# A change to a kernel

A Trainium2 kernel in raw Bass for eight cores. Each change is traced through the code before it is run; then its result is given, and at the end why.

## The inputs

From the reference program:

~~~python
kernel_name = 'mk_sandwich_d1_jaxref_r8_7ac624'
~~~

The reference program's inputs, by name, type and shape, before any split over the cores:

~~~text
L0_attn_hidden_states: float32 [4, 256, 512]
L0_attn_Wq: float32 [4096, 512]
L0_attn_Wk_down: float32 [256, 512]
L0_attn_Wv_down: float32 [256, 512]
L0_attn_Wk_up: float32 [1024, 256]
L0_attn_Wv_up: float32 [1024, 256]
L0_attn_Wo: float32 [512, 4096]
L0_ffn_gate_w: float32 [16, 512]
L0_ffn_w_gate_up: float32 [16, 256, 512]
L0_ffn_w_down: float32 [16, 512, 128]
L0_ffn_shared_w_gate_up: float32 [1024, 512]
L0_ffn_shared_w_down: float32 [512, 512]
~~~

## The kernel

This version passes the check below. Parts that the changes do not touch are left out, as marked.

~~~python
from contextlib import ExitStack
import concourse.bass as bass
from concourse import mybir
ALU = mybir.AluOpType
ACT = mybir.ActivationFunctionType
AX_X = mybir.AxisListType.X
F32 = mybir.dt.float32
F32R = mybir.dt.float32r
P = 128
EPS = 1e-5
MASKED = -1e30
N_CORES = 8
B, S, HID = 4, 256, 512
OWN, BLOCK = 128, 64
CH = HID // P
NG, HPG, D = 8, 4, 128
LAT = 64
UPC = 2
KT = S // P
EARLY, LATE = slice(0, P), slice(P, P + S)
NE, INTER, SHARED = 16, 128, 512
N_SHARED_PAIRS = SHARED // INTER // 2
PAIRS = N_SHARED_PAIRS + NE // 2
QUARTER = 512
RAW_SLOTS, CUT_SLOTS = 6, 5
PROJECTED = [((), ())] * 2 + [((i,), (i,)) for i in range(NG - 4)] + [((NG - 4,), (NG - 4, NG - 3)), ((NG - 2,), (NG - 2,))]
def weight_stream():
    stream = [("q", 0), ("lat", 0), ("q", 1), ("k", 0), ("v", 0)]
    for i in range(NG):
        stream += [("o", j) for j in PROJECTED[i][0] + PROJECTED[i][1]]
        if i + 2 < NG:
            stream.append(("q", i + 2))
    stream += [("o", NG - 1), ("gu", 0)]
    for u in range(PAIRS):
        if u + 1 < PAIRS:
            stream.append(("gu", u + 1))
        if u >= 1:
            stream.append(("dn", u - 1))
    stream.append(("dn", PAIRS - 1))
    return list(dict.fromkeys(stream))
STREAM = weight_stream()
AT = {what: c for c, what in enumerate(STREAM)}
def quarters(c):
    return 2 if STREAM[c][0] == "dn" else 4
BY_QUARTERS = 2
def piece_quarters(c):
    return 1 if c < BY_QUARTERS else 2
WHOLE = ("k", "v")
CUT = [c for c, (what, _) in enumerate(STREAM) if what not in WHOLE]
RING_AT = {c: n for n, c in enumerate(CUT)}
PIECES = [(c, q) for c in CUT for q in range(0, quarters(c), piece_quarters(c))]
PIECE_AT = {(c, q + j): n for n, (c, q) in enumerate(PIECES) for j in range(piece_quarters(c))}
def pieces_to(what):
    return sum(c <= AT[what] for c, _ in PIECES)
TO_CUT = [("q", i + 3) for i in range(NG - 3)] + [("o", NG - 3), ("o", NG - 1), ("gu", 0)]
FFN_TO_CUT = [("gu", 3)] + [("dn", u) for u in range(1, PAIRS - 2)] + [("dn", PAIRS - 1)] * 2
WARM_START, WARM_FIRST, WARM_MIDDLE = 9, 15, 11
def build_program(nc, x, mask_in, w_q, w_lat, w_k, w_v, w_o, w_gate, w_gu, w_dn, out):
    dram = {"q": w_q, "o": w_o, "gu": w_gu, "dn": w_dn, "lat": w_lat, "k": w_k, "v": w_v}
    with ExitStack() as top:
        def sem(name):
            return top.enter_context(nc.semaphore(name))
        stages = []
        def allocators(stack):
            stages.append(stack)
            def tensor(name, shape, dt=F32):
                return stack.enter_context(nc.sbuf_tensor(name, shape, dt))
            return tensor, lambda name, shape: (tensor(f"{name}_hi", shape, F32R), tensor(f"{name}_lo", shape, F32R))
        def free():
            stages.pop().close()
        def fp(t):
            return t.bitcast(F32)
        psS = top.enter_context(nc.psum_tensor("psS", [P, 2, 512], F32))
        psT = top.enter_context(nc.psum_tensor("psT", [P, 2, 512], F32))
        psO = top.enter_context(nc.psum_tensor("psO", [P, 512], F32))
        psQ = top.enter_context(nc.psum_tensor("psQ", [P, 512], F32))
        psX = top.enter_context(nc.psum_tensor("psX", [P, 512], F32))
        psW = top.enter_context(nc.psum_tensor("psW", [P, 512], F32))
# ... lines 79 to 83 left out
        bank_hid = [psT[:, 0, 0:2 * OWN], psT[:, 1, 0:2 * OWN]]
        bank_y = [psO[:, 0:HID // 2], psQ[:, 0:HID // 2]]
        bank_x1 = [psX[:, 0:2 * P], psQ[:, 0:2 * P]]
        bank_logits = psW[:, 0:NE]
        sb, cut_pair = allocators(top)
        raw = [sb(f"raw{i}", [P, 4 * QUARTER]) for i in range(RAW_SLOTS)]
        cut_hi, cut_lo = zip(*[cut_pair(f"cut{i}", [P, 4 * QUARTER]) for i in range(CUT_SLOTS)])
        ident = sb("ident", [P, P])
        neg_half = sb("neg_half", [P, 1])
        waiter = sb("waiter", [P, 2])
        mask = sb("mask", [P, P + S])
        x_own, xn_own = sb("x_own", [P, HID]), sb("xn_own", [P, HID])
        xT_hi, xT_lo = cut_pair("xT", [P, CH, S])
        bn = sb("bn", [P, 5, 12])
        mean_var = sb("mean_var", [P, 5, 2])
        veps = sb("veps", [P, 5])
        rstd = sb("rstd", [P, 5])
        q_sb = sb("q_sb", [P, HPG * D])
        q_turned = sb("q_turned", [P, 2, HPG, BLOCK])
        smax, nmax = sb("smax", [P, 4]), sb("nmax", [P, 4])
        rsum, rinv = sb("rsum", [P, 4]), sb("rinv", [P, 4])
        w_g = sb("w_g", [P, CH, NE])
        rank = sb("rank", [P, NE])
        gate_p, left, first, second = (sb(n, [P, NE]) for n in ("gate_p", "left", "first", "second"))
        comb = sb("comb", [P, NE])
        top1, top2, low_rank = (sb(n, [P, 1]) for n in ("top1", "top2", "low_rank"))
        tmax, tsum, tinv = (sb(n, [P, 1]) for n in ("tmax", "tsum", "tinv"))
        sb, cut_pair = allocators(ExitStack())
        lat = sb("lat", [P, 2, 2 * UPC, S])[:, :, 0:UPC, :]
        x_other, xn_other = sb("x_other", [P, HID]), sb("xn_other", [P, HID])
        free()
        sb, cut_pair = allocators(ExitStack())
        o_cut = {slot: cut_pair(f"o{slot}", [P, HPG, OWN]) for slot in (1, 2, 0)}
        o_hi, o_lo = zip(*[o_cut[slot] for slot in range(3)])
        pT_hi, pT_lo = cut_pair("pT", [P, 3 * 2 * P])
        probs = sb("probs", [P, 2, P + S])
        k_t = sb("k_t", [P, NG, S])
        v_hi, v_lo = cut_pair("v", [P, KT, NG * D])
        free()
        sb, cut_pair = allocators(ExitStack())
        x1 = sb("x1", [P, HID])
        x1T = sb("x1T", [P, CH, OWN])
        y_mid = sb("y_mid", [P, HID])
        silu = sb("silu", [P, 2, 2 * INTER])
        hid = sb("hid", [P, 2, 2 * INTER])
        hid_hi, hid_lo = cut_pair("hid", [P, 2, 2 * OWN])
        free()
        x_in, xn = (x_own, x_other), (xn_own, xn_other)
        x_landed = [sem(f"x_landed{i}") for i in range(2)]
        mask_landed = sem("mask_landed")
        gate_landed = sem("gate_landed")
        first_landed = [[sem(f"first_landed{c}_{q}") for q in range(4)] for c in range(BY_QUARTERS)]
        raw_landed = [sem(f"raw_landed{i}") for i in range(RAW_SLOTS)]
        out_stored = sem("out_stored")
        const_step, consts_ready = sem("const_step"), sem("consts_ready")
        hi_done, cut_done = sem("hi_done"), sem("cut_done")
        stat_step, veps_done, rstd_done = sem("stat_step"), sem("veps_done"), sem("rstd_done")
        normed = sem("normed")
        turn_mm, xT_hi_done, xT_lo_done = sem("turn_mm"), sem("xT_hi_done"), sem("xT_lo_done")
        lat_mm, lat_even_done, lat_odd_done = sem("lat_mm"), sem("lat_even_done"), sem("lat_odd_done")
        k_mm, k_done = sem("k_mm"), sem("k_done")
        v_mm, v_hi_done, v_lo_done = sem("v_mm"), sem("v_hi_done"), sem("v_lo_done")
        q_mm, q_sb_done, qT_mm = sem("q_mm"), sem("q_sb_done"), sem("qT_mm")
        q_done = sem("q_done")
        score_mm, score_max, nmax_done = sem("score_mm"), sem("score_max"), sem("nmax_done")
        exp_done, rinv_done, prob_done = sem("exp_done"), sem("rinv_done"), sem("prob_done")
        pT_mm, pT_hi_done, pT_lo_done = sem("pT_mm"), sem("pT_hi_done"), sem("pT_lo_done")
        o_mm, o_hi_done, o_lo_done = sem("o_mm"), sem("o_hi_done"), sem("o_lo_done")
        w_mm = sem("w_mm")
        x_centred, a_centred = sem("x_centred"), sem("a_centred")
        x1_added, x1_shifted = sem("x1_added"), sem("x1_shifted")
        x1T_done, router_mm, router_exp, router_step = sem("x1T_done"), sem("router_mm"), sem("router_exp"), sem("router_step")
        gu_mm, silu_done, hid_done = sem("gu_mm"), sem("silu_done"), sem("hid_done")
        hT_mm, hid_hi_done, hid_lo_done = sem("hT_mm"), sem("hid_hi_done"), sem("hid_lo_done")
        d_mm, y_half = sem("d_mm"), sem("y_half")
        y_centred, y_added = sem("y_centred"), sem("y_added")
        def landed(c, q):
            if c < len(first_landed):
                return first_landed[c][q], 16
            slot = c % RAW_SLOTS
            return raw_landed[slot], 16 * (c // RAW_SLOTS + (slot >= len(first_landed)))
        def used_up(c):
            what, i = STREAM[c]
            return {"q": (q_mm, i + 1), "lat": (lat_mm, 4), "k": (k_mm, NG), "v": (v_mm, 4), "o": (w_mm, i + 1),
                    "gu": (gu_mm, i + 1), "dn": (d_mm, i + 1)}[what]
        def is_cut(c, q):
            return cut_done, PIECE_AT[c, q] + 1
        def raw_piece(c, q):
            return raw[c % RAW_SLOTS][:, q * QUARTER:(q + piece_quarters(c)) * QUARTER]
        def cut_piece(slots, c, q):
            return slots[RING_AT[c] % CUT_SLOTS][:, q * QUARTER:(q + piece_quarters(c)) * QUARTER]
        def lat_view(bank, e):
            return bank[LAT * e:LAT * e + LAT, 0:S].rearrange("p (t a c r) -> p r a c t", a=2, c=UPC, r=2)
        X0, X1, A, R, Y = range(5)
        STAT_STEPS = 2
        block = top.enter_context(nc.Block())
        @block.sync
        def _(sp):
            def chunk(c):
                before = c - RAW_SLOTS
                if before >= 0 and STREAM[before][0] in WHOLE:
                    sp.wait_ge(*used_up(before))
                elif before >= 0:
                    sp.wait_ge(cut_done, sum(k <= before for k, _ in PIECES))
                what, i = STREAM[c]
                cols = quarters(c) * QUARTER
                slot = c % RAW_SLOTS
                sp.dma_start(raw[slot][:, 0:cols], dram[what][i]).then_inc(raw_landed[slot], 16)
            sp.dma_start(x_in[0][:], x[0:P]).then_inc(x_landed[0], 16)
            for c in range(len(first_landed)):
                for q in range(4):
                    at = slice(q * QUARTER, (q + 1) * QUARTER)
                    sp.dma_start(raw[c][:, at], dram[STREAM[c][0]][0][:, at]).then_inc(first_landed[c][q], 16)
                    if c == 0 and q == 0:
                        sp.dma_start(x_in[1][:], x[P:2 * P]).then_inc(x_landed[1], 16)
            for c in range(len(first_landed), len(STREAM)):
                chunk(c)
                if c == AT["k", 0]:
                    sp.dma_start(mask[:], mask_in).then_inc(mask_landed, 16)
                if c == RAW_SLOTS:
                    sp.dma_start(w_g[:], w_gate.rearrange("p (c e) -> p c e", c=CH)).then_inc(gate_landed, 16)
            sp.wait_ge(y_added, 1)
            sp.dma_start(out[:, 0:HID // 2], xn[0][:, 0:HID // 2]).then_inc(out_stored, 16)
            sp.wait_ge(out_stored, 32)
        @block.gpsimd
        def _(pool):
            nc.gpsimd.memset(ident[:], 0.0).then_inc(const_step, 1)
            nc.gpsimd.memset(neg_half[:], -0.5).then_inc(const_step, 1)
            pool.wait_ge(const_step, 2)
            nc.gpsimd.affine_select(out=ident[:], in_=ident[:], compare_op=ALU.not_equal, fill=1.0, base=0,
                                    pattern=[[-1, P]], channel_multiplier=1).then_inc(consts_ready, 1)
            def deviation(row):
                pool.wait_ge(veps_done, row + 1)
                nc.gpsimd.tensor_tensor(rstd[:, row:row + 1], veps[:, row:row + 1], neg_half[:],
                                        ALU.pow).then_inc(rstd_done, 1)
            for row in (X0, X1, A, R, Y):
                deviation(row)
        @block.tensor
        def _(pe):
            def three(dst, hi_l, lo_l, hi_r, lo_r, start, stop):
                nc.tensor.matmul(dst, hi_l, hi_r, start=start, stop=False)
                nc.tensor.matmul(dst, hi_l, lo_r, start=False, stop=False)
                return nc.tensor.matmul(dst, lo_l, hi_r, start=False, stop=stop)
            def three_each(dst, pairs, low_ready, start, stop):
                for n, (hi_l, _, (hi_r, lo_r)) in enumerate(pairs):
                    nc.tensor.matmul(dst, hi_l, hi_r, start=start and n == 0, stop=False)
                    nc.tensor.matmul(dst, hi_l, lo_r, start=False, stop=False)
                pe.wait_ge(*low_ready)
                for n, (_, lo_l, (hi_r, _)) in enumerate(pairs):
                    mm = nc.tensor.matmul(dst, lo_l, hi_r, start=False, stop=stop and n == len(pairs) - 1)
                return mm
            def weights(c, cols):
                pe.wait_ge(*is_cut(c, cols.start // QUARTER))
                slot = RING_AT[c] % CUT_SLOTS
                return cut_hi[slot][:, cols], cut_lo[slot][:, cols]
            def whole(c, cols):
                pe.wait_ge(*landed(c, 0))
                return raw[c % RAW_SLOTS][:, cols]
            def keep_warm(n):
                for _ in range(n):
                    nc.tensor.matmul(psX[:, 0:P], ident[:], ident[:], start=True, stop=True)
            def turn_x(t):
                for c in range(CH):
                    if t == 0 and c % 2 == 0:
                        pe.wait_ge(normed, 1 + c // 2)
                    if t == 1 and c == 0:
                        pe.wait_ge(normed, 3)
                    mm = nc.tensor.transpose(bank_x[t][:, c * P:(c + 1) * P], xn[t][:, c * P:(c + 1) * P], ident[:])
                mm.then_inc(turn_mm, 1)
            def queries(g, chs=range(CH)):
                if g:
                    pe.wait_ge(q_sb_done, g)
                if g in (2, 3):
                    pe.wait_ge(k_done, 2 * g + 2)
                pe.wait_ge(xT_hi_done, 1)
                for c in chs:
                    term = (xT_hi[:, c, 0:OWN], xT_lo[:, c, 0:OWN],
                            weights(AT["q", g], slice(c * QUARTER, (c + 1) * QUARTER)))
                    mm = three_each(psQ[:], [term], (xT_lo_done, 1), c == 0, c == CH - 1)
                    if c == CH - 1:
                        mm.then_inc(q_mm, 1)
            def turn_queries(g):
                pe.wait_ge(q_sb_done, g + 1)
                if g:
                    pe.wait_ge(q_done, g)
                for h in range(HPG):
                    mm = nc.tensor.transpose(psX[:, h * P:(h + 1) * P], q_sb[:, h * D:(h + 1) * D], ident[:])
                mm.then_inc(qT_mm, 1)
            def latents():
                pe.wait_ge(xT_lo_done, 2)
                for c, j in [(c, j) for js in ((0, 1), (2, 3)) for c in range(CH) for j in js]:
                    hi, lo = weights(AT["lat", 0], slice(c * QUARTER + j * P, c * QUARTER + (j + 1) * P))
                    mm = three(bank_lat[j][:, 0:S], hi, lo, xT_hi[:, c, :], xT_lo[:, c, :], c == 0, c == CH - 1)
                    if c == CH - 1:
                        mm.then_inc(lat_mm, 1)
            def latents_ready():
                pe.wait_ge(lat_even_done, 8)
                pe.wait_ge(lat_odd_done, 8)
            def keys(g, bank):
                for c in range(UPC):
                    at = c * NG * D + g * D
                    mm = nc.tensor.matmul(bank, whole(AT["k", 0], slice(at, at + D)), lat[:, 0, c, :],
                                          start=c == 0, stop=c == UPC - 1)
                mm.then_inc(k_mm, 1)
            def early_keys(g):
                latents_ready()
                if g >= 2:
                    pe.wait_ge(k_done, g - 1)
                keys(g, bank_k[g % 2][:, 0:S])
            def late_keys(g):
                pe.wait_ge(q_sb_done, g // 2)
                for j in range(2):
                    keys(g + j, psQ[:, j * S:(j + 1) * S])
            def values(n):
                t, half = n % 2, n // 2
                if n >= 2:
                    pe.wait_ge(v_lo_done, n)
                for c in range(UPC):
                    at = c * NG * D + half * QUARTER
                    mm = nc.tensor.matmul(bank_v[n], lat[:, 1, c, t * P:(t + 1) * P],
                                          whole(AT["v", 0], slice(at, at + QUARTER)), start=c == 0, stop=c == UPC - 1)
                mm.then_inc(v_mm, 1)
            def scores(g):
                pe.wait_ge(q_done, g + 1)
                pe.wait_ge(k_done, g + 1)
                if g:
                    pe.wait_ge(score_max, 4 * g)
                for pair in range(2):
                    heads = slice(2 * pair, 2 * pair + 2)
                    nc.tensor.matmul(psS[:, pair, EARLY], q_turned[:, 0, heads, :], k_t[:, g, 0:P], start=True, stop=True)
                    nc.tensor.matmul(psS[:, pair, LATE], q_turned[:, 1, heads, :], k_t[:, g, :], start=True,
                                     stop=True).then_inc(score_mm, 1)
            def turn_probs(g):
                pe.wait_ge(prob_done, 4 * g + 4)
                if g:
                    pe.wait_ge(pT_lo_done, g)
                else:
                    pe.wait_ge(k_done, 4)
                for pair in range(2):
                    to = pair * P
                    nc.tensor.transpose(psT[:, 0, to:to + P], probs[:, pair, 0:P], ident[:])
                    nc.tensor.transpose(psT[:, 0, 2 * P + to:3 * P + to], probs[:, pair, P:2 * P], ident[:])
                    mm = nc.tensor.transpose(psT[:, 1, to:to + P], probs[:, pair, 2 * P:3 * P], ident[:])
                mm.then_inc(pT_mm, 1)
            def attend(g):
# ... lines 329 to 331 left out
                if g % 4 == 0:
                    pe.wait_ge(v_lo_done, 2 * (g // 4) + 2)
                at = slice(g * D, (g + 1) * D)
                tiles = ((psO[:], slice(0, 4 * P)), (psO[:, 2 * P:4 * P], slice(4 * P, 6 * P)))
                for t, (dst, cols) in enumerate(tiles):
                    nc.tensor.matmul(dst, v_hi[:, t, at], pT_hi[:, cols], start=t == 0, stop=False)
                    nc.tensor.matmul(dst, v_lo[:, t, at], pT_hi[:, cols], start=False, stop=False)
                pe.wait_ge(pT_lo_done, g + 1)
                for t, (dst, cols) in enumerate(tiles):
                    mm = nc.tensor.matmul(dst, v_hi[:, t, at], pT_lo[:, cols], start=False, stop=t == 1)
                mm.then_inc(o_mm, 1)
            def project(g, heads):
                pe.wait_ge(o_hi_done, g + 1)
                if g == 0:
                    pe.wait_ge(v_lo_done, 4)
                mm = three_each(psW[:], [(o_hi[g % 3][:, h, :], o_lo[g % 3][:, h, :],
                                          weights(AT["o", g], slice(h * QUARTER, (h + 1) * QUARTER))) for h in heads],
                                (o_lo_done, g + 1), g == 0 and 0 in heads, g == NG - 1 and HPG - 1 in heads)
                if HPG - 1 in heads:
                    mm.then_inc(w_mm, 1)
            pe.wait_ge(consts_ready, 1)
            keep_warm(WARM_START)
# ... lines 354 to 389 left out
            def turn_x1():
                for c in range(CH):
                    if c % 2 == 0:
                        pe.wait_ge(x1_added, 1 + c // 2)
                    mm = nc.tensor.transpose(bank_x1[c // 2][:, c % 2 * P:(c % 2 + 1) * P], x1[:, c * P:(c + 1) * P],
                                             ident[:])
                    if c % 2:
                        mm.then_inc(turn_mm, 1)
            def gate_up(u, chs):
                pe.wait_ge(xT_hi_done, 3 + chs[-1] // 2)
                if u >= 2:
                    pe.wait_ge(hid_done, u - 1)
                for cs in (chs,) if u == 0 else [(c,) for c in chs]:
                    terms = [(xT_hi[:, c, 0:OWN], xT_lo[:, c, 0:OWN],
                              weights(AT["gu", u], slice(c * QUARTER, (c + 1) * QUARTER))) for c in cs]
                    mm = three_each(bank_gu[u % 2], terms, (xT_lo_done, 3 + cs[-1] // 2), 0 in cs, CH - 1 in cs)
                if CH - 1 in chs:
                    mm.then_inc(gu_mm, 1)
            def logits():
                pe.wait_ge(x1T_done, 2)
                pe.wait_ge(gate_landed, 16)
                for c in range(CH):
                    mm = nc.tensor.matmul(bank_logits, x1T[:, c, :], w_g[:, c, :], start=c == 0, stop=c == CH - 1)
                mm.then_inc(router_mm, 1)
            def turn_hidden(u):
                pe.wait_ge(hid_done, u + 1)
                if u >= 2:
                    pe.wait_ge(hid_lo_done, u - 1)
                for j in range(2):
                    mm = nc.tensor.transpose(bank_hid[u % 2][:, j * OWN:(j + 1) * OWN],
                                             hid[:, u % 2, j * INTER:(j + 1) * INTER], ident[:])
                mm.then_inc(hT_mm, 1)
            def down(u):
                pe.wait_ge(hid_hi_done, u + 1)
                ats = [slice(j * OWN, (j + 1) * OWN) for j in range(2)]
                for half in range(2):
                    cols = [slice(j * QUARTER + half * HID // 2, j * QUARTER + (half + 1) * HID // 2) for j in range(2)]
                    terms = [(hid_hi[:, u % 2, ats[j]], hid_lo[:, u % 2, ats[j]], weights(AT["dn", u], cols[j]))
                             for j in range(2)]
                    mm = three_each(bank_y[half], terms, (hid_lo_done, u + 1), u == 0, u == PAIRS - 1)
                    if half == 0 and u == PAIRS - 1:
                        mm.then_inc(y_half, 1)
                mm.then_inc(d_mm, 1)
# ... lines 433 to 444 left out
        def _(dve):
            n_cut, n_stat = [0], [0]
            def cut(n):
                for c, q in PIECES[n_cut[0]:n_cut[0] + n]:
                    n_cut[0] += 1
                    dve.wait_ge(hi_done, n_cut[0])
                    nc.vector.tensor_tensor(cut_piece(cut_lo, c, q), raw_piece(c, q), fp(cut_piece(cut_hi, c, q)),
                                            ALU.subtract).then_inc(cut_done, 1)
            def stats(row, src):
                nc.vector.bn_stats(bn[:, row, 0:6], src).then_inc(stat_step, 1)
                moments(row, bn[:, row, 0:6])
            def moments(row, parts):
                n_stat[0] += STAT_STEPS
                dve.wait_ge(stat_step, n_stat[0] - 1)
                nc.vector.bn_aggr(mean_var[:, row, :], parts).then_inc(stat_step, 1)
                dve.wait_ge(stat_step, n_stat[0])
                nc.vector.tensor_scalar(veps[:, row:row + 1], mean_var[:, row, 1:2], EPS, None,
                                        ALU.add).then_inc(veps_done, 1)
            def normalise(dst, src, row, parts):
                dve.wait_ge(rstd_done, row + 1)
                for part in range(parts):
                    at = slice(part * HID // parts, (part + 1) * HID // parts)
                    nc.vector.tensor_scalar(dst[:, at], src[:, at], mean_var[:, row, 0:1], rstd[:, row:row + 1],
                                            ALU.subtract, ALU.mult).then_inc(normed, 1)
            def low(done_hi, count, dst, src, hi, done, by=1):
                dve.wait_ge(done_hi, count)
                nc.vector.tensor_tensor(dst, src, fp(hi), ALU.subtract).then_inc(done, by)
            def xT_low(t):
                at = slice(t * P, (t + 1) * P)
                low(xT_hi_done, t + 1, xT_lo[:, :, at], bank_x[t].rearrange("p (c q) -> p c q", c=CH),
                    xT_hi[:, :, at], xT_lo_done)
            def odd_latents(j):
                dve.wait_ge(lat_mm, j + 1)
                src, head = lat_view(bank_lat[j], 1), 2 * j + 1
                for r in range(2):
                    nc.vector.tensor_copy(lat[LAT * r:LAT * r + LAT, :, :, head * 32:head * 32 + 32],
                                          src[:, r]).then_inc(lat_odd_done, 1)
            def v_low(n):
                at = slice(n // 2 * QUARTER, (n // 2 + 1) * QUARTER)
                low(v_hi_done, n + 1, v_lo[:, n % 2, at], bank_v[n], v_hi[:, n % 2, at], v_lo_done)
            def o_low(g):
                low(o_hi_done, g + 1, o_lo[g % 3][:].rearrange("p h (e q) -> p h e q", e=2),
                    psO[:].rearrange("p (e h q) -> p h e q", e=2, h=HPG),
                    o_hi[g % 3][:].rearrange("p h (e q) -> p h e q", e=2), o_lo_done)
            def row_max(g):
                for pair in range(2):
                    dve.wait_ge(score_mm, 2 * g + pair + 1)
                    nc.vector.memset(waiter[:, pair:pair + 1], 0.0)
                    for k, cols in enumerate((EARLY, LATE)):
                        i = 2 * pair + k
                        nc.vector.tensor_tensor_reduce(
                            out=probs[:, pair, cols], in0=psS[:, pair, cols], in1=mask[:, cols], scale=float(D) ** -0.5,
                            scalar=-3e38, op0=ALU.add, op1=ALU.max, accum_out=smax[:, i:i + 1]).then_inc(score_max, 1)
                dve.wait_ge(score_max, 4 * g + 4)
                nc.vector.tensor_scalar(nmax[:], smax[:], -1.0, None, ALU.mult).then_inc(nmax_done, 1)
            def normalise_probs(g):
                dve.wait_ge(exp_done, 4 * g + 4)
                nc.vector.reciprocal(rinv[:], rsum[:]).then_inc(rinv_done, 1)
                dve.wait_ge(rinv_done, g + 1)
                for i in range(4):
                    p = probs[:, i // 2, (EARLY, LATE)[i % 2]]
                    nc.vector.tensor_scalar(p, p, rinv[:, i:i + 1], None, ALU.mult).then_inc(prob_done, 1)
            def pT_low(g):
                low(pT_hi_done, g + 1, pT_lo[:], psT[:].rearrange("p a b -> p (a b)")[:, 0:6 * P], pT_hi[:], pT_lo_done)
# ... lines 509 to 511 left out
            stats(X0, x_in[0][:])
            normalise(xn[0], x_in[0], X0, 2)
            xT_low(0)
            cut(1)
            dve.wait_ge(x_landed[1], 16)
            stats(X1, x_in[1][:])
            cut(1)
            normalise(xn[1], x_in[1], X1, 1)
            cut(2)
            xT_low(1)
            nc.vector.tensor_scalar(x_in[0][:], x_in[0][:], mean_var[:, X0, 0:1], None,
                                    ALU.subtract).then_inc(x_centred, 1)
            cut(pieces_to(("lat", 0)) - n_cut[0])
            odd_latents(0)
            odd_latents(1)
            cut(pieces_to(("q", 1)) - n_cut[0])
            odd_latents(2)
            odd_latents(3)
# ... lines 530 to 532 left out
            v_low(0)
            cut(1)
            v_low(1)
            cut(1)
            for i in range(NG):
                todo = pieces_to(TO_CUT[i]) - n_cut[0]
                pT_low(i)
                if i + 1 < NG:
                    row_max(i + 1)
                cut(min(2, todo))
                if i + 1 < NG:
                    normalise_probs(i + 1)
                o_low(i)
                if i < 2:
                    v_low(i + 2)
                cut(todo - min(2, todo))
            cut(2)
            n_router = [NE]
            def then(ins):
                n_router[0] += 1
                ins.then_inc(router_step, 1)
                dve.wait_ge(router_step, n_router[0])
            dve.wait_ge(w_mm, NG)
            stats(A, psW[:])
            nc.vector.tensor_scalar(y_mid[:], psW[:], mean_var[:, A, 0:1], None, ALU.subtract).then_inc(a_centred, 1)
            dve.wait_ge(x_centred, 1)
            dve.wait_ge(a_centred, 1)
            dve.wait_ge(rstd_done, A + 1)
            for half in range(2):
                at = slice(half * HID // 2, (half + 1) * HID // 2)
                nc.vector.scalar_tensor_tensor(out=x1[:, at], in0=y_mid[:, at], scalar=rstd[:, A:A + 1],
                                               in1=x_in[0][:, at], op0=ALU.mult, op1=ALU.add).then_inc(x1_added, 1)
            dve.wait_ge(x1_added, 2)
            stats(R, x1[:])
            for half in range(2):
                cs = slice(2 * half, 2 * half + 2)
                low(xT_hi_done, 3 + half, xT_lo[:, cs, 0:OWN],
                    bank_x1[half].rearrange("p (c q) -> p c q", c=2), xT_hi[:, cs, 0:OWN], xT_lo_done)
            cut(3)
            def route():
                dve.wait_ge(router_mm, 1)
                then(nc.vector.tensor_reduce(tmax[:], bank_logits, AX_X, ALU.max))
                then(nc.vector.tensor_scalar(gate_p[:], bank_logits, tmax[:], None, ALU.subtract))
                dve.wait_ge(router_exp, 1)
                then(nc.vector.tensor_reduce(tsum[:], gate_p[:], AX_X, ALU.add))
                then(nc.vector.reciprocal(tinv[:], tsum[:]))
                then(nc.vector.tensor_scalar(gate_p[:], gate_p[:], tinv[:], None, ALU.mult))
            def choose(best, chosen, among):
                then(nc.vector.tensor_reduce(best[:], among[:], AX_X, ALU.max))
                then(nc.vector.scalar_tensor_tensor(out=chosen[:], in0=among[:], scalar=best[:], in1=rank[:],
                                                    op0=ALU.is_equal, op1=ALU.mult))
                then(nc.vector.tensor_reduce(low_rank[:], chosen[:], AX_X, ALU.max))
                then(nc.vector.tensor_scalar(chosen[:], rank[:], low_rank[:], None, ALU.is_equal))
            def combine():
                then(nc.vector.tensor_tensor(tsum[:], top1[:], top2[:], ALU.add))
                then(nc.vector.reciprocal(tinv[:], tsum[:]))
                then(nc.vector.tensor_tensor(tinv[:], tinv[:], rstd[:, R:R + 1], ALU.mult))
                then(nc.vector.tensor_tensor(first[:], first[:], second[:], ALU.add))
                then(nc.vector.scalar_tensor_tensor(out=comb[:], in0=first[:], scalar=tinv[:], in1=gate_p[:],
                                                    op0=ALU.mult, op1=ALU.mult))
            def hidden(u):
# ... lines 594 to 597 left out
                if u < N_SHARED_PAIRS:
                    nc.vector.scalar_tensor_tensor(
                        out=hid[:, u % 2, :], in0=silu[:, u % 2, :], scalar=rstd[:, R:R + 1],
                        in1=gate_up[:, 2 * INTER:4 * INTER], op0=ALU.mult, op1=ALU.mult).then_inc(hid_done, 1)
                    return
                for j in range(2):
                    e = 2 * (u - N_SHARED_PAIRS) + j
                    at = slice(j * INTER, (j + 1) * INTER)
                    last = nc.vector.scalar_tensor_tensor(
                        out=hid[:, u % 2, at], in0=silu[:, u % 2, at], scalar=comb[:, e:e + 1],
                        in1=gate_up[:, (2 + j) * INTER:(3 + j) * INTER], op0=ALU.mult, op1=ALU.mult)
                last.then_inc(hid_done, 1)
            def hidden_low(u):
                low(hid_hi_done, u + 1, hid_lo[:, u % 2, :], bank_hid[u % 2], hid_hi[:, u % 2, :], hid_lo_done)
            dve.wait_ge(rstd_done, R + 1)
            route()
            nc.vector.tensor_scalar(x1[:], x1[:], mean_var[:, X0, 0:1], None, ALU.add).then_inc(x1_shifted, 1)
            for u in range(PAIRS):
                todo = pieces_to(FFN_TO_CUT[u]) - n_cut[0]
                if u < PAIRS - 1:
                    hidden(u)
                ahead = todo if u >= PAIRS - 2 else (todo + 1) // 2
                cut(ahead)
                if u == PAIRS - 2:
                    hidden(u + 1)
# ... lines 623 to 625 left out
                if u == N_SHARED_PAIRS - 1:
# ... lines 627 to 630 left out
                    todo = ahead
                cut(todo - ahead)
            dve.wait_ge(y_half, 1)
            nc.vector.bn_stats(bn[:, Y, 0:6], bank_y[0])
# ... lines 635 to 637 left out
            for half in range(2):
                at = slice(half * HID // 2, (half + 1) * HID // 2)
                nc.vector.tensor_scalar(y_mid[:, at], bank_y[half], mean_var[:, Y, 0:1], None,
                                        ALU.subtract).then_inc(y_centred, 1)
            dve.wait_ge(x1_shifted, 1)
            dve.wait_ge(rstd_done, Y + 1)
            for half in range(2):
                at = slice(half * HID // 2, (half + 1) * HID // 2)
                dve.wait_ge(y_centred, half + 1)
                nc.vector.scalar_tensor_tensor(out=xn[0][:, at], in0=y_mid[:, at], scalar=rstd[:, Y:Y + 1], in1=x1[:, at],
                                               op0=ALU.mult, op1=ALU.add).then_inc(y_added, 1)
        @block.scalar
        def _(act):
            n_cut = [0]
            def copy(dst, src):
                return nc.scalar.activation(dst, src, ACT.Copy)
            def cut(n):
                for c, q in PIECES[n_cut[0]:n_cut[0] + n]:
                    n_cut[0] += 1
                    act.wait_ge(*landed(c, q))
                    if RING_AT[c] >= CUT_SLOTS:
                        act.wait_ge(*used_up(CUT[RING_AT[c] - CUT_SLOTS]))
                    copy(cut_piece(cut_hi, c, q), raw_piece(c, q)).then_inc(hi_done, 1)
            def high(mm, count, dst, src, done):
                act.wait_ge(mm, count)
                copy(dst, src).then_inc(done, 1)
            def xT_high(t):
                high(turn_mm, t + 1, xT_hi[:, :, t * P:(t + 1) * P], bank_x[t].rearrange("p (c q) -> p c q", c=CH),
                     xT_hi_done)
            def even_latents(j):
                act.wait_ge(lat_mm, j + 1)
                src, head = lat_view(bank_lat[j], 0), 2 * j
                for r in range(2):
                    copy(lat[LAT * r:LAT * r + LAT, :, :, head * 32:head * 32 + 32], src[:, r]).then_inc(lat_even_done, 1)
            def k_out(g):
                act.wait_ge(k_mm, g + 1)
                copy(k_t[:, g, :], bank_k[g % 2][:, 0:S]).then_inc(k_done, 1)
            def late_k_out(g):
                act.wait_ge(k_mm, g + 2)
                two = psQ[:].rearrange("p (g k) -> p g k", g=2)
                copy(k_t[:, g:g + 2, :], two).then_inc(k_done, 2)
            def v_high(n):
                high(v_mm, n + 1, v_hi[:, n % 2, n // 2 * QUARTER:(n // 2 + 1) * QUARTER], bank_v[n], v_hi_done)
            def q_out(g):
                if g:
                    act.wait_ge(qT_mm, g)
                high(q_mm, g + 1, q_sb[:], psQ[:], q_sb_done)
            def q_turn_out(g):
                act.wait_ge(qT_mm, g + 1)
                if g:
                    act.wait_ge(score_mm, 2 * g)
                copy(q_turned[:], psX[:].rearrange("p (h e q) -> p e h q", h=HPG, e=2)).then_inc(q_done, 1)
            def exponentials(g):
                act.wait_ge(nmax_done, g + 1)
                for i in range(4):
                    p = probs[:, i // 2, (EARLY, LATE)[i % 2]]
                    nc.scalar.activation(p, p, ACT.Exp, bias=nmax[:, i:i + 1],
                                         accum_out=rsum[:, i:i + 1]).then_inc(exp_done, 1)
            def pT_high(g):
                high(pT_mm, g + 1, pT_hi[:], psT[:].rearrange("p a b -> p (a b)")[:, 0:6 * P], pT_hi_done)
            def o_high(g):
                if g >= 3:
                    act.wait_ge(w_mm, g - 2)
                high(o_mm, g + 1, o_hi[g % 3][:].rearrange("p h (e q) -> p h e q", e=2),
                     psO[:].rearrange("p (e h q) -> p h e q", e=2, h=HPG), o_hi_done)
            xT_high(0)
            cut(4)
            xT_high(1)
            cut(pieces_to(("lat", 0)) - n_cut[0])
            q_out(0)
            even_latents(0)
            even_latents(1)
            cut(pieces_to(("q", 1)) - n_cut[0])
            even_latents(2)
            even_latents(3)
# ... lines 713 to 719 left out
            k_out(3)
            cut(1)
            v_high(1)
            q_turn_out(1)
            cut(1)
            for i in range(NG):
                todo = pieces_to(TO_CUT[i]) - n_cut[0]
                pT_high(i)
                if i < 2:
                    late_k_out(2 * i + 4)
                cut(min(2, todo))
                if i + 1 < NG:
                    exponentials(i + 1)
                o_high(i)
                if i + 2 < NG:
                    q_out(i + 2)
                if i < 2:
                    v_high(i + 2)
                cut(todo - min(2, todo))
                if i + 2 < NG:
                    q_turn_out(i + 2)
            cut(4)
            def silu_gate(u):
                act.wait_ge(gu_mm, u + 1)
                if u >= 2:
                    act.wait_ge(hid_done, u - 1)
                nc.scalar.activation(silu[:, u % 2, :], bank_gu[u % 2][:, 0:2 * INTER], ACT.Silu,
                                     scale=rstd[:, R:R + 1]).then_inc(silu_done, 1)
            def hidden_high(u):
                high(hT_mm, u + 1, hid_hi[:, u % 2, :], bank_hid[u % 2], hid_hi_done)
            cut(2)
            for half in range(2):
                high(turn_mm, 3 + half, xT_hi[:, 2 * half:2 * half + 2, 0:OWN],
                     bank_x1[half].rearrange("p (c q) -> p c q", c=2), xT_hi_done)
            for half in range(2):
                high(xT_lo_done, 3 + half, x1T[:, 2 * half:2 * half + 2, :],
                     bank_x1[half].rearrange("p (c q) -> p c q", c=2), x1T_done)
            act.wait_ge(router_step, NE + 2)
            act.wait_ge(rstd_done, R + 1)
            nc.scalar.activation(gate_p[:], gate_p[:], ACT.Exp, scale=rstd[:, R:R + 1]).then_inc(router_exp, 1)
            for u in range(PAIRS):
                todo = pieces_to(FFN_TO_CUT[u]) - n_cut[0]
                if u < PAIRS - 1:
                    silu_gate(u)
                ahead = todo if u >= PAIRS - 2 else (todo + 1) // 2
                cut(ahead)
                if u == PAIRS - 2:
                    silu_gate(u + 1)
                hidden_high(u)
                cut(todo - ahead)
            act.wait_ge(y_added, 2)
            act.dma_start(out[:, HID // 2:], xn[0][:, HID // 2:]).then_inc(out_stored, 16)
def owned_blocks(half):
    return (0, 3, 1, 2) if half == 0 else (1, 2, 0, 3)
def causal_mask(half):
    import numpy as np
    tokens = np.concatenate([np.arange(b * BLOCK, (b + 1) * BLOCK) for b in owned_blocks(half)])
    octets = tokens[::8] // 8
    key_at = (np.arange(NG)[:, None] * (S // 8) + octets[None, :]).reshape(S)
    early = np.where(key_at[None, 0:P] <= tokens[0:BLOCK, None], 0.0, MASKED)
    late = np.where(key_at[None, :] <= tokens[BLOCK:OWN, None], 0.0, MASKED)
    one = np.concatenate([early, late], axis=1)
    return np.concatenate([one, one], axis=0).astype(np.float32)
def kernel(L0_attn_hidden_states, L0_attn_Wq, L0_attn_Wk_down, L0_attn_Wv_down, L0_attn_Wk_up, L0_attn_Wv_up,
           L0_attn_Wo, L0_ffn_gate_w, L0_ffn_w_gate_up, L0_ffn_w_down, L0_ffn_shared_w_gate_up,
# ... lines 785 to 790 left out
    w_q = np.asarray(L0_attn_Wq).reshape(NG, HPG * D, CH, P).transpose(0, 3, 2, 1).reshape(NG, P, CH * HPG * D)
    w_o = np.asarray(L0_attn_Wo).reshape(HID, NG, HPG, D).transpose(1, 3, 2, 0).reshape(NG, P, HPG * HID)
    down_k = np.asarray(L0_attn_Wk_down).reshape(NG, LAT // 2, HID)
    down_v = np.asarray(L0_attn_Wv_down).reshape(NG, LAT // 2, HID)
    w_lat = np.concatenate([down_k, down_v], axis=1).reshape(NG * LAT, CH, P).transpose(2, 1, 0).reshape(1, P, CH * HID)
    w_k, w_v = (np.asarray(w).reshape(NG * D, UPC, P).transpose(2, 1, 0).reshape(1, P, UPC * NG * D)
                for w in (L0_attn_Wk_up, L0_attn_Wv_up))
    shared = np.asarray(L0_ffn_shared_w_gate_up).reshape(2, 2 * N_SHARED_PAIRS, INTER, HID).transpose(1, 0, 2, 3)
    routed = np.asarray(L0_ffn_w_gate_up).reshape(NE, 2, INTER, HID)
    w_gu = np.concatenate([shared, routed], axis=0).reshape(PAIRS, 2, 2, INTER, CH, P)
    w_gu = w_gu.transpose(0, 5, 4, 2, 1, 3).reshape(PAIRS, P, CH * 4 * INTER)
    shared = np.asarray(L0_ffn_shared_w_down).reshape(HID, 2 * N_SHARED_PAIRS, INTER).transpose(1, 2, 0)
    routed = np.asarray(L0_ffn_w_down).transpose(0, 2, 1)
    w_dn = np.concatenate([shared, routed], axis=0).reshape(PAIRS, 2, INTER, HID)
    w_dn = w_dn.transpose(0, 2, 1, 3).reshape(PAIRS, P, 2 * HID)
    w_gate = np.asarray(L0_ffn_gate_w).reshape(NE, CH, P).transpose(2, 1, 0).reshape(P, CH * NE)
    weights = {"w_q": c(w_q), "w_lat": c(w_lat), "w_k": c(w_k), "w_v": c(w_v), "w_o": c(w_o), "w_gate": c(w_gate),
# ... lines 808 to 815 left out
    args = [nc.dram_tensor(n, a.shape, mybir.dt.from_np(a.dtype), kind="ExternalInput").ap()
            for n, a in cores[0].items()]
    args.append(nc.dram_tensor("out", (OWN, HID), F32, kind="ExternalOutput").ap())
# ... lines 819 to 827 left out
~~~

## The check

Each version is built for the chip and then run in the instruction-level simulator with its race detector on. The run must end, and the outputs must be finite and agree with the reference within bounds. A version can fail by a data race, a semaphore race, a deadlock, NaN or inf, wrong values, a read of memory that it has not written, or a refusal by the build. The simulator fills memory that was never written with NaN and refuses most reads of bytes that still belong to an earlier tile.

## Change 1, to the kernel above

~~~diff
--- before.py
+++ after.py
@@ -52,7 +52,7 @@
 PIECE_AT = {(c, q + j): n for n, (c, q) in enumerate(PIECES) for j in range(piece_quarters(c))}
 def pieces_to(what):
     return sum(c <= AT[what] for c, _ in PIECES)
-TO_CUT = [("q", i + 3) for i in range(NG - 3)] + [("o", NG - 3), ("o", NG - 1), ("gu", 0)]
+TO_CUT = [("o", i) for i in range(NG - 3)] + [("o", NG - 2), ("gu", 0), ("gu", 2)]
 FFN_TO_CUT = [("gu", 3)] + [("dn", u) for u in range(1, PAIRS - 2)] + [("dn", PAIRS - 1)] * 2
 WARM_START, WARM_FIRST, WARM_MIDDLE = 9, 15, 11
 def build_program(nc, x, mask_in, w_q, w_lat, w_k, w_v, w_o, w_gate, w_gu, w_dn, out):
@@ -92,7 +92,7 @@
         neg_half = sb("neg_half", [P, 1])
         waiter = sb("waiter", [P, 2])
         mask = sb("mask", [P, P + S])
-        x_own, xn_own = sb("x_own", [P, HID]), sb("xn_own", [P, HID])
+        x_own = sb("x_own", [P, HID])
         xT_hi, xT_lo = cut_pair("xT", [P, CH, S])
         bn = sb("bn", [P, 5, 12])
         mean_var = sb("mean_var", [P, 5, 2])
@@ -110,7 +110,7 @@
         tmax, tsum, tinv = (sb(n, [P, 1]) for n in ("tmax", "tsum", "tinv"))
         sb, cut_pair = allocators(ExitStack())
         lat = sb("lat", [P, 2, 2 * UPC, S])[:, :, 0:UPC, :]
-        x_other, xn_other = sb("x_other", [P, HID]), sb("xn_other", [P, HID])
+        x_other, xn_other, xn_own = (sb(n, [P, HID]) for n in ("x_other", "xn_other", "xn_own"))
         free()
         sb, cut_pair = allocators(ExitStack())
         o_cut = {slot: cut_pair(f"o{slot}", [P, HPG, OWN]) for slot in (1, 2, 0)}
@@ -119,11 +119,13 @@
         probs = sb("probs", [P, 2, P + S])
         k_t = sb("k_t", [P, NG, S])
         v_hi, v_lo = cut_pair("v", [P, KT, NG * D])
+        w_whole = {what: sb(f"w_{what}_raw", [P, 4 * QUARTER]) for what in WHOLE}
         free()
         sb, cut_pair = allocators(ExitStack())
         x1 = sb("x1", [P, HID])
         x1T = sb("x1T", [P, CH, OWN])
         y_mid = sb("y_mid", [P, HID])
+        y_out = sb("y_out", [P, HID])
         silu = sb("silu", [P, 2, 2 * INTER])
         hid = sb("hid", [P, 2, 2 * INTER])
         hid_hi, hid_lo = cut_pair("hid", [P, 2, 2 * OWN])
@@ -134,6 +136,7 @@
         gate_landed = sem("gate_landed")
         first_landed = [[sem(f"first_landed{c}_{q}") for q in range(4)] for c in range(BY_QUARTERS)]
         raw_landed = [sem(f"raw_landed{i}") for i in range(RAW_SLOTS)]
+        whole_landed = {what: sem(f"{what}_landed") for what in WHOLE}
         out_stored = sem("out_stored")
         const_step, consts_ready = sem("const_step"), sem("consts_ready")
         hi_done, cut_done = sem("hi_done"), sem("cut_done")
@@ -160,16 +163,17 @@
         def landed(c, q):
             if c < len(first_landed):
                 return first_landed[c][q], 16
-            slot = c % RAW_SLOTS
-            return raw_landed[slot], 16 * (c // RAW_SLOTS + (slot >= len(first_landed)))
+            n = RING_AT[c]
+            slot = n % RAW_SLOTS
+            return raw_landed[slot], 16 * (n // RAW_SLOTS + (slot >= len(first_landed)))
         def used_up(c):
             what, i = STREAM[c]
-            return {"q": (q_mm, i + 1), "lat": (lat_mm, 4), "k": (k_mm, NG), "v": (v_mm, 4), "o": (w_mm, i + 1),
+            return {"q": (q_mm, i + 1), "lat": (lat_mm, 4), "o": (w_mm, i + 1),
                     "gu": (gu_mm, i + 1), "dn": (d_mm, i + 1)}[what]
         def is_cut(c, q):
             return cut_done, PIECE_AT[c, q] + 1
         def raw_piece(c, q):
-            return raw[c % RAW_SLOTS][:, q * QUARTER:(q + piece_quarters(c)) * QUARTER]
+            return raw[RING_AT[c] % RAW_SLOTS][:, q * QUARTER:(q + piece_quarters(c)) * QUARTER]
         def cut_piece(slots, c, q):
             return slots[RING_AT[c] % CUT_SLOTS][:, q * QUARTER:(q + piece_quarters(c)) * QUARTER]
         def lat_view(bank, e):
@@ -180,14 +184,14 @@
         @block.sync
         def _(sp):
             def chunk(c):
-                before = c - RAW_SLOTS
-                if before >= 0 and STREAM[before][0] in WHOLE:
-                    sp.wait_ge(*used_up(before))
-                elif before >= 0:
-                    sp.wait_ge(cut_done, sum(k <= before for k, _ in PIECES))
                 what, i = STREAM[c]
+                if what in WHOLE:
+                    sp.dma_start(w_whole[what][:], dram[what][i]).then_inc(whole_landed[what], 16)
+                    return
+                slot, before = RING_AT[c] % RAW_SLOTS, RING_AT[c] - RAW_SLOTS
+                if before >= 0:
+                    sp.wait_ge(cut_done, sum(k <= CUT[before] for k, _ in PIECES))
                 cols = quarters(c) * QUARTER
-                slot = c % RAW_SLOTS
                 sp.dma_start(raw[slot][:, 0:cols], dram[what][i]).then_inc(raw_landed[slot], 16)
             sp.dma_start(x_in[0][:], x[0:P]).then_inc(x_landed[0], 16)
             for c in range(len(first_landed)):
@@ -200,10 +204,10 @@
                 chunk(c)
                 if c == AT["k", 0]:
                     sp.dma_start(mask[:], mask_in).then_inc(mask_landed, 16)
-                if c == RAW_SLOTS:
+                if c == AT["q", 2]:
                     sp.dma_start(w_g[:], w_gate.rearrange("p (c e) -> p c e", c=CH)).then_inc(gate_landed, 16)
             sp.wait_ge(y_added, 1)
-            sp.dma_start(out[:, 0:HID // 2], xn[0][:, 0:HID // 2]).then_inc(out_stored, 16)
+            sp.dma_start(out[:, 0:HID // 2], y_out[:, 0:HID // 2]).then_inc(out_stored, 16)
             sp.wait_ge(out_stored, 32)
         @block.gpsimd
         def _(pool):
@@ -236,9 +240,9 @@
                 pe.wait_ge(*is_cut(c, cols.start // QUARTER))
                 slot = RING_AT[c] % CUT_SLOTS
                 return cut_hi[slot][:, cols], cut_lo[slot][:, cols]
-            def whole(c, cols):
-                pe.wait_ge(*landed(c, 0))
-                return raw[c % RAW_SLOTS][:, cols]
+            def whole(what, cols):
+                pe.wait_ge(whole_landed[what], 16)
+                return w_whole[what][:, cols]
             def keep_warm(n):
                 for _ in range(n):
                     nc.tensor.matmul(psX[:, 0:P], ident[:], ident[:], start=True, stop=True)
@@ -282,7 +286,7 @@
             def keys(g, bank):
                 for c in range(UPC):
                     at = c * NG * D + g * D
-                    mm = nc.tensor.matmul(bank, whole(AT["k", 0], slice(at, at + D)), lat[:, 0, c, :],
+                    mm = nc.tensor.matmul(bank, whole("k", slice(at, at + D)), lat[:, 0, c, :],
                                           start=c == 0, stop=c == UPC - 1)
                 mm.then_inc(k_mm, 1)
             def early_keys(g):
@@ -301,7 +305,7 @@
                 for c in range(UPC):
                     at = c * NG * D + half * QUARTER
                     mm = nc.tensor.matmul(bank_v[n], lat[:, 1, c, t * P:(t + 1) * P],
-                                          whole(AT["v", 0], slice(at, at + QUARTER)), start=c == 0, stop=c == UPC - 1)
+                                          whole("v", slice(at, at + QUARTER)), start=c == 0, stop=c == UPC - 1)
                 mm.then_inc(v_mm, 1)
             def scores(g):
                 pe.wait_ge(q_done, g + 1)
@@ -546,7 +550,6 @@
                 if i < 2:
                     v_low(i + 2)
                 cut(todo - min(2, todo))
-            cut(2)
             n_router = [NE]
             def then(ins):
                 n_router[0] += 1
@@ -568,7 +571,7 @@
                 cs = slice(2 * half, 2 * half + 2)
                 low(xT_hi_done, 3 + half, xT_lo[:, cs, 0:OWN],
                     bank_x1[half].rearrange("p (c q) -> p c q", c=2), xT_hi[:, cs, 0:OWN], xT_lo_done)
-            cut(3)
+            cut(2)
             def route():
                 dve.wait_ge(router_mm, 1)
                 then(nc.vector.tensor_reduce(tmax[:], bank_logits, AX_X, ALU.max))
@@ -644,7 +647,7 @@
             for half in range(2):
                 at = slice(half * HID // 2, (half + 1) * HID // 2)
                 dve.wait_ge(y_centred, half + 1)
-                nc.vector.scalar_tensor_tensor(out=xn[0][:, at], in0=y_mid[:, at], scalar=rstd[:, Y:Y + 1], in1=x1[:, at],
+                nc.vector.scalar_tensor_tensor(out=y_out[:, at], in0=y_mid[:, at], scalar=rstd[:, Y:Y + 1], in1=x1[:, at],
                                                op0=ALU.mult, op1=ALU.add).then_inc(y_added, 1)
         @block.scalar
         def _(act):
@@ -738,7 +741,7 @@
                 cut(todo - min(2, todo))
                 if i + 2 < NG:
                     q_turn_out(i + 2)
-            cut(4)
+            cut(1)
             def silu_gate(u):
                 act.wait_ge(gu_mm, u + 1)
                 if u >= 2:
@@ -768,7 +771,7 @@
                 hidden_high(u)
                 cut(todo - ahead)
             act.wait_ge(y_added, 2)
-            act.dma_start(out[:, HID // 2:], xn[0][:, HID // 2:]).then_inc(out_stored, 16)
+            act.dma_start(out[:, HID // 2:], y_out[:, HID // 2:]).then_inc(out_stored, 16)
 def owned_blocks(half):
     return (0, 3, 1, 2) if half == 0 else (1, 2, 0, 3)
 def causal_mask(half):
~~~

### Trace

1. The hunks, in order.
- `TO_CUT`: per-iteration targets of the ACT and DVE `cut` calls.
- `xn_own` leaves the permanent region for the first temporary stage, beside `lat`.
- `w_whole` adds two [P, 2048] F32 tensors at the end of stage 2; `y_out` enters stage 3 after `y_mid`.
- `whole_landed` adds two semaphores.
- `landed`, `raw_piece` and `chunk` now number the raw slots by `RING_AT`, and `used_up` drops k and v; k and v no longer occupy the ring.
- The `w_g` DMA trigger moves to `AT["q", 2]`; the stores read `y_out`.
- PE `whole`, `keys` and `values` read `w_whole`.
- DVE: `cut(2)` after the loop is removed, `cut(3)` becomes `cut(2)`, and the last op writes `y_out`.
- ACT: `cut(4)` becomes `cut(1)`, and its store reads `y_out`.

2. Ring numbers. The order is q0=0, lat=1, q1=2, q2=3, q3=4, o0=5, q4=6, o1=7, q5=8, o2=9, q6=10, o3=11, q7=12, o4=13, o5=14, o6=15, o7=16, gu0=17, gu1=18, gu2=19, dn0=20, gu3=21, dn1=22. Cumulative pieces: q0 4, lat 8, q1 10, q2 12, q3 14, o0 16, q4 18, o1 20, q5 22, o2 24, q6 26, o3 28, q7 30, o4 32, o5 34, o6 36, o7 38, gu0 40, gu1 42, gu2 44, dn0 45, gu3 47, dn1 48. The old targets were 14, 18, 22, 26, 30, 34, 38, 40. The new ones are 16, 20, 24, 28, 32, 36, 40, 44. The list has 5+1+1+1 = 8 entries, one per trip. Every new target is at or above the old one, so no weight is cut in a later trip than before.

3. Space. Permanent: raw 49152 and cut 81920 give 131072. Adding ident 512, neg_half 4, waiter 8, mask 1536, x_own 2048 and xT 8192 gives 143372. bn 240, mean_var 40, veps 20 and rstd 20 give 143692; q_sb and q_turned 4096 give 147788. The four maxima and sums 64, w_g 256, the six [P, NE] tensors 384 and the six singles 24 give 148516. Stage 2: o 12288, pT 6144, probs 3072, k_t 8192, v 16384 and w_whole 16384 total 62464. The sum is 210980. Rounding small tensors to 32 bytes adds about 348, giving 211328. The Trainium skill's page on SBUF gives 224 KiB less 16 KiB for descriptor scratch, 212992 bytes. About 1.6 KB remains. The old total, 196644 before rounding, already exceeded 192 KiB, so that smaller limit cannot be the one enforced.

4. Does moved `xn_own` meet live bytes? Stage 1 offsets: lat 0–8192, x_other to 10240, xn_other to 12288, xn_own to 14336. Stage 2 puts `pT_hi` at 12288–15360. `normalise(xn[0], ...)` writes xn_own and the PE reads it in `turn_x(0)`, which raises `turn_mm`. ACT waits for that in `xT_high(0)`, well before `pT_high(0)`, which waits for `pT_mm` 1. The overlap is ordered. The last computation no longer needs xn_own, because both stores and the producer name `y_out`.

5. Do `w_k_raw` (46080–54272) and `w_v_raw` (54272–62464) meet another tensor? Stage 1 ends at 14336. Stage 3, eight tensors of 2048 bytes each, ends at 16384. Within stage 2 they follow `v_lo`. The early DMA, which has no wait, therefore overwrites nothing. Each has one DMA of [P, 2048], the width of `dram["k"][0]`, and one semaphore reaching 16. `whole` waits for 16 before every matmul, so all data has landed. The operands remain F32, the raw ring's type.

6. Stage 3 shifts: y_out over o2_lo (6144–8192), silu over o0_hi, hid over o0_lo, hid_hi over pT_hi, hid_lo (14336–16384) over the tail of pT_hi and the start of pT_lo. Could ACT write `silu` while o0_hi is read? Group 6 uses slot 0. `silu_gate(0)` waits `gu_mm` 1, `gate_up(0)` waits `xT_hi_done` 3, and that follows x1, written after `dve.wait_ge(w_mm, NG)`. Project 6 and `o_low(6)` are finished. `hid_hi` follows `hT_mm` 1, after DVE's `pT_low(7)` and the PE's group 7 reads, which precede `w_mm` 8 through `o_mm`. `hid_lo` follows `hid_hi_done`. These close by the same chain; `y_out` is later still.

7. Raw-ring counts. n=2: slot 2, wait 16·(0+1)=16, its first DMA. n=6: slot 0, 16·(1+0)=16, the first on `raw_landed[0]` because first_landed served n=0. n=8: slot 2, 32. n=19: slot 1, 16·3=48, after DMAs n=7, 13 and 19. The refill for n=6 waits for `cut_done` 4, q0's pieces. For n=19 it waits for ring 13's pieces, 32. DVE's subtract follows ACT's copy through `hi_done`, so both raw readers are finished. Only one DMA per slot semaphore is in flight, since `cut_done` implies the former landing was observed.

8. Can ACT's new cuts deadlock? Ring n waits for ring n-5 to be used. Trip 0: q3, then o0 needing q_mm 1. Trip 1: q4 needs lat_mm 4, o1 needs q_mm 2. Trip 2: q5 needs q_mm 3, o2 needs q_mm 4. Trip 3: q6 needs w_mm 1, o3 needs q_mm 5. Trip 4: w_mm 2, q_mm 6. Trip 5: w_mm 3, q_mm 7. Trip 6: w_mm 4, q_mm 8. Trip 7: gu1 needs w_mm 5, gu2 w_mm 6.
The q_mm values precede or equal those already awaited by `q_out` on ACT.

9. The w_mm waits in trips 3 to 6 now precede `exponentials(i + 1)`. The PE loop that calls `project` is left out. `PROJECTED`, which also orders the stream, attaches group 0 to trip 2, group 1 to trip 3, 2 to 4, 3 to 5, 4 and 5 to 6, and 6 to 7. On that printed schedule trip 3's wait for w_mm 1 needs PE trip 2, whose projection needs o_hi_done 1, o_lo_done 1, v_lo_done 4 and o0 cut in trip 0. None needs exponentials 4. Trip 6's w_mm 4 needs project 3 in PE trip 5. Trip 7 needs projects 4 and 5, both in PE trip 6. No cycle appears; exact placement inside a PE trip is unseen.

10. Can the DMA, DVE and ACT form a cycle? Ring n's load needs ring n-6 cut. Two rings are cut per trip, so that cut lies three trips earlier: ring 19 in trip 7 needs ring 13 from trip 4. DVE cuts follow the matching ACT cuts. It closes.

11. The seam after the loop. ACT stands at 44; `cut(1)` reaches 45 (dn0, w_mm 7), and `cut(2)` reaches 47 (gu3, w_mm 8). Project 7 needs o7, cut in trip 6, and `o_high(7)`, already issued. DVE stands at 44 and reaches 46 after the xT lows. At u=0 ACT has todo 0. DVE has todo 47-46=1 and cuts it, leaving both at 47. At u=1 both go to 48, as before. DVE waits at most for hi_done 46 at the seam, which ACT gives before waiting on turn_mm; no loop forms. Removing `cut(2)` removes no wait needed by `stats(A, psW[:])`, whose own wait is w_mm 8.

12. `w_g` moves from stream position 6 to 5; its destination is permanent and `gate_landed` 16 guards it. `out_stored` still totals 32, with y_added 1 and 2 guarding the two halves of `y_out`.

13. Weighing. No printed line gives a fault. The riskiest new access is the early `w_whole` DMA into stage 2; its disjoint offsets and `pe.wait_ge(whole_landed[what], 16)` close it. The residual risks are the unseen PE loop against the earlier w_mm waits, and the roughly 1.6 KB space margin. The forecast is a pass.

Verdict before the run: it passes the check (chance of passing: 90 in 100).

### Result

The version passed the check. It also gave the right result on a Trainium2 chip.

## Why change 1 passed

A near version read memory that it had not written, or went out of bounds:

~~~text
RuntimeError: Attempt to read data for sbuf tensor y_out (id: 73) accessed memory that's potentially conflicting with
  - o2_lo (line 67, 
~~~

From that version to this one:

~~~diff
--- before.py
+++ after.py
@@ -648,5 +648,5 @@
                 at = slice(half * HID // 2, (half + 1) * HID // 2)
                 dve.wait_ge(y_centred, half + 1)
-                nc.vector.scalar_tensor_tensor(out=xn[0][:, at], in0=y_mid[:, at], scalar=rstd[:, Y:Y + 1], in1=x1[:, at],
+                nc.vector.scalar_tensor_tensor(out=y_out[:, at], in0=y_mid[:, at], scalar=rstd[:, Y:Y + 1], in1=x1[:, at],
                                                op0=ALU.mult, op1=ALU.add).then_inc(y_added, 1)
         @block.scalar
~~~

The change splits one name into two. `xn_own` now lives in the first temporary stage, and both output DMAs read the new `y_out`. The easiest break is a store whose source nobody writes under that name. The DVE's last op closes it. It writes `out=y_out[:, at]` for both halves and increments `y_added`; the store of the first half waits for 1, that of the second for 2. `out_stored` still reaches 32.

In the near version that op wrote `xn[0][:, at]`. `y_added` was still incremented, so the waits could be met, yet `y_out` had no writer. The message names a read of `y_out` conflicting with `o2_lo`. Summing the allocations puts both at bytes 6144 to 8192 of the region shared by the stages, so the bytes still belonged to `o2_lo`. The deciding rule, that bytes of an earlier tensor may not be read, comes from the check and its message.

The overwrite of `o2_lo` is ordered: slot 2 last serves group 5, and `dve.wait_ge(w_mm, NG)` comes before every stage 3 computation. The early k and v loads land at 46080 to 62464 of that region, beyond stage 1 (14336) and stage 3 (16384), and each matmul using them waits for `whole_landed[what], 16`.

The trace in hindsight. The forecast was right. Step 4 decided it, noting that both stores and the producer name `y_out`; step 6 placed it over `o2_lo`, the tensor the near version's message names. The recounts agree: targets 16 to 44, 210980 bytes before rounding, seam counts 45, 46 and 47. Steps 9 and 13 rest partly on the left-out PE loop, with project placement inferred from `PROJECTED`. The pass settles for this version the two open doubts, the earlier `w_mm` waits in trips 3 to 6 and the space margin of about 1,500 bytes. The chip run gave the right result as well.

To carry over. When a result moves to a new buffer, check that the producer writes that name as well as that every store reads it, because a count such as `y_added` rises whichever buffer was written. Where the old buffer moves to a temporary stage, also check who owns its bytes at each use.
